# A change to a kernel

A Trainium2 kernel in raw Bass. Each change is traced through the code before it is run; then its result is given, and at the end why.

## The inputs

From the reference program:

~~~python
kernel_name = 'mk_seq_postln_d1_jaxref_r4_f91004'
_drawn_inputs = setup_inputs
def setup_inputs(seed: int=0):
    np.random.seed(seed)
    _w = jnp.asarray
    def _L0_attn_setup():
        import jax, jax.numpy as jnp
        import numpy as np
        B_SZ, L, D, N, R = (2, 512, 512, 128, 128)
        key = jax.random.key(seed)
        ks = jax.random.split(key, 8)
        s = lambda k, shape: jax.random.normal(k, shape, jnp.float32) * 0.02
        return {'x': jax.random.normal(ks[0], (B_SZ, L, D), jnp.float32), 'norm_w': jnp.ones((D,), jnp.float32), 'select_proj_w': s(ks[1], (D, D)), 'select_proj_b': jnp.zeros((D,), jnp.float32), 'select_gate': jnp.ones((D,), jnp.float32), 'x_proj_w': s(ks[2], (R + 2 * N, D)), 'dt_proj_w': s(ks[3], (D, R)), 'dt_proj_b': jnp.zeros((D,), jnp.float32), 'A_log': s(ks[4], (D, N)), 'D_param': jnp.ones((D,), jnp.float32), 'out_proj_w': s(ks[5], (D, D))}
    _L0_attn_in = _L0_attn_setup()
    def _L0_ffn_setup():
        import jax, jax.numpy as jnp
        import numpy as np
        DIM_IN = 512
        DIM_HIDDEN = 2048
        key = jax.random.key(seed)
        k_x, k_g, k_u, k_d = jax.random.split(key, 4)
        s_in = 1.0 / np.sqrt(DIM_IN)
        s_hid = 1.0 / np.sqrt(DIM_HIDDEN)
        x = jax.random.normal(k_x, (4, 512, DIM_IN), dtype=jnp.float32)
        w_gate = jax.random.uniform(k_g, (DIM_HIDDEN, DIM_IN), jnp.float32, -s_in, s_in)
        w_up = jax.random.uniform(k_u, (DIM_HIDDEN, DIM_IN), jnp.float32, -s_in, s_in)
        w_down = jax.random.uniform(k_d, (DIM_IN, DIM_HIDDEN), jnp.float32, -s_hid, s_hid)
        return {'x': x, 'w_gate': w_gate, 'w_up': w_up, 'w_down': w_down}
    _L0_ffn_in = _L0_ffn_setup()
    _d = {'L0_attn_x': _L0_attn_in['x'], 'L0_attn_norm_w': _L0_attn_in['norm_w'], 'L0_attn_select_proj_w': _L0_attn_in['select_proj_w'], 'L0_attn_select_proj_b': _L0_attn_in['select_proj_b'], 'L0_attn_select_gate': _L0_attn_in['select_gate'], 'L0_attn_x_proj_w': _L0_attn_in['x_proj_w'], 'L0_attn_dt_proj_w': _L0_attn_in['dt_proj_w'], 'L0_attn_dt_proj_b': _L0_attn_in['dt_proj_b'], 'L0_attn_A_log': _L0_attn_in['A_log'], 'L0_attn_D_param': _L0_attn_in['D_param'], 'L0_attn_out_proj_w': _L0_attn_in['out_proj_w'], 'L0_ffn_w_gate': _L0_ffn_in['w_gate'], 'L0_ffn_w_up': _L0_ffn_in['w_up'], 'L0_ffn_w_down': _L0_ffn_in['w_down']}
    _x0 = _d['L0_attn_x']
    _d['L0_attn_x'] = jax.random.normal(jax.random.fold_in(jax.random.key(seed), 1), (2, 1024, 512), dtype=_x0.dtype)
    del _x0
    return _d
def setup_inputs(seed=0):
    import zlib
    import numpy as np
    out = dict(_drawn_inputs(seed))
    spreads = {'L0_attn_norm_w': (1.0, 0.2),
     'L0_attn_select_proj_b': (0.0, 0.8),
     'L0_attn_select_gate': (1.0, 0.6),
     'L0_attn_dt_proj_b': (0.0, 0.8),
     'L0_attn_D_param': (1.0, 0.2)}
    factors = {'L0_attn_dt_proj_w': 8.0, 'L0_attn_A_log': 38.692}
    for name, (base, spread) in spreads.items():
        noise = np.random.default_rng([zlib.crc32(name.encode()), seed]).standard_normal(out[name].shape)
        drawn = base * np.exp(spread * noise) if base else spread * noise
        out[name] = jnp.asarray(drawn.astype(out[name].dtype))
    for name, factor in factors.items():
        out[name] = (out[name] * factor).astype(out[name].dtype)
    return out
~~~

## The kernel

This version passes the check below. Parts that the changes do not touch are left out, as marked.

~~~python
from contextlib import ExitStack
import concourse.bass as bass
from concourse import mybir
BATCH, SEQ, D, N, R, HID = 2, 1024, 512, 128, 128, 2048
P = 128
KB = D // P
TB = 128
CHUNKS = SEQ // TB
TC = BATCH * TB
TOK = BATCH * SEQ
HB = HID // P
XP = R + 2 * N
NV = 4
G = 4
GP = P // G
BS = 4
PAIR = 2
COLS = BATCH * BS * GP
BLOCKS = SEQ // BS
TILES_P = KB // PAIR * BLOCKS
PER_CHUNK = TB // BS
A_RING = 4
CS = 8
# ... lines 24 to 32 stand in the diff
SLOTS = 2
HB_RING = 4
TILES_14 = 3
TILES_IN_A = 16
def exp_slot(q):
    return max(4 * q - 8 * (A_RING - 1), 2 * (q - 2))
EXP_AT = {exp_slot(q): q for q in range(2, TILES_P)}
P_AT = {exp_slot(q) - (2 if exp_slot(q) > 2 * (q - 2) else 0): q for q in range(2, TILES_P)}
DEXP_AHEAD = 8
EMPTIED_BY = {"ms": "root", "sel": "gate", "xp": "xpc", "dtp": "pre", "ut": "utc", "yt": "ymc", "outp": "ln1",
              "vt": "vtc", "gu": "act", "down": "dnc", "back": "ln2"}
PARTS = {"sel": 2, "outp": 2, "gu": 2, "down": 4}
AHEAD = ("ms", "sel", "xp", "dtp", "ut")
# ... lines 46 to 52 stand in the diff
        yield from [("sel", 2 * j, 3), ("sel", 2 * j + 1, 4), ("gate", j, 1)]
    yield "mask", 0, 1
    yield "mask", 1, 3
    for j in range(2):
        yield "xs", j, 0
# ... lines 58 to 64 stand in the diff
UNITS = CHUNKS + 1
def halves(x):
# ... lines 67 to 73 stand in the diff
    for w in ws:
# ... lines 75 to 90 stand in the diff
    yield "rest", 0, 2 * wide
# ... lines 92 to 102 stand in the diff
    if c < LAST:
        threads.append([0, c + 1, list(stages_before())])
    if c == LAST:
        threads.append([2 * SLOTS * GP + 4, LAST, list(stages_behind(LAST))])
    if c > 0:
        x = c - 1 if c < CHUNKS else LAST + 1
        threads.append([0, x, list(stages_behind(x))])
    emptied, taken = 0, {}
    while threads:
        thread = min(threads, key=lambda t: t[0])
        slot, x, stages = thread
        stage, j, gap = stages[0]
        stage, star = stage.rstrip("*"), stage.endswith("*")
        first = stage in EMPTIED_BY and j % PARTS.get(stage, 1) == 0
        if first and slot < emptied:
            thread[0] = emptied
            continue
        if first:
            place = slot
            for s, _, g in stages:
                if s == EMPTIED_BY[stage]:
                    break
                place += g
            emptied = place + 1
        if stage in PIECES:
            group = -(-slot // GROUP)
            columns = 2 * P if stage in ("gm", "gp") and x >= LAST else 4 * P
            while taken.get(group, 0) + columns > 4 * P:
                group += 1
            taken[group] = taken.get(group, 0) + columns
            plan.setdefault(GROUP * group, []).append((stage, x, j))
            thread[0] = thread[0] if star else GROUP * (group + 1)
        else:
            plan.setdefault(slot, []).append((stage, x, j))
# ... lines 137 to 142 left out
def build(nc, xT, x_rows, vecs, d_row, sel_wT, xproj_wT, dt_wT, out_wT, A_log, gu_w, down_w, out_rows):
# ... lines 144 to 146 left out
    ctx = ExitStack()
    with ctx:
        def sb(name, shape):
            return ctx.enter_context(nc.sbuf_tensor(name, shape, f32))
        def ps(name, shape):
            return ctx.enter_context(nc.psum_tensor(name, shape, f32))
# ... lines 153 to 159 stand in the diff
        half = sb("half", [P, 1])
        eps_rms = sb("eps_rms", [P, 1])
        eps_ln = sb("eps_ln", [P, 1])
        vec = sb("vec", [P, NV, KB])
        half_gate = sb("half_gate", [P, KB])
        half_gate_bias = sb("half_gate_bias", [P, KB])
# ... lines 166 to 172 left out
        BCt = [sb(f"BCt{i}", [P, 2, TC]) for i in range(2)]
        dexp = sb("dexp", [P, E_RING, PAIR * BATCH, BS, GP])
        a = sb("a", [P, A_RING, BATCH, BS, D])
        u_bc = sb("u_bc", [P, U_RING, BATCH * D])
# ... lines 177 to 179 left out
        pre = sb("pre", [P, 2, TC])
        t_both = sb("t_both", [P, 2, 2, TC])
        t_exp, t_one = t_both[:, 0, :, :], t_both[:, 1, :, :]
        ut_sb = [t.rearrange("p k t -> p (k t)") for t in (t_exp, t_one)]
        rstd = sb("rstd", [P, TC])
        xp_out = rstd
# ... lines 186 to 192 stand in the diff
        sg = sb("sg", [P, HB_RING, TC])
        up = sb("up", [P, HB_RING, TC])
        w_ring = sb("w_ring", [P, W_RING, WT])
        flat_U = U[:, :, :].rearrange("p k t -> p (k t)")
        flat_sel = w_sel[:, :, :].rearrange("p k m -> p (k m)")
        flat_xp = w_xp[:, :, :].rearrange("p k m -> p (k m)")
# ... lines 199 to 202 left out
        def v(x, w):
            return flat_U[:, D:] if x == LAST else v_all[:, w, :]
        def ymodT(x, w):
            return w_dt[:, :] if x == LAST else ymodT_all[:, w, :]
        def squares(x):
            if x == LAST:
                return pre[:, :, :].rearrange("p k t -> p (k t)")
            return gated_all[:, KB:KB + 2, :, :].rearrange("p b w t -> p (b w t)")
# ... lines 211 to 226 left out
        def tile_of(x, j):
            if x == LAST:
                return tiles_14[j % TILES_14]
            if x > LAST:
                flat = a[:, :, :, :, :].rearrange("p i b t d -> p (i b t d)")
                return flat[:, j % TILES_IN_A * WT:(j % TILES_IN_A + 1) * WT]
            return w_ring[:, (TILES * x + j) % W_RING, :]
        def loaded(x, j):
            if x == LAST:
                return d_w14[j % TILES_14], 16 * (j // TILES_14 + 1)
            if x > LAST:
                return d_w15[j % TILES_IN_A], 16 * (j // TILES_IN_A + 1)
            return d_w[(TILES * x + j) % W_RING], 16 * ((TILES * x + j) // W_RING + 1)
# ... lines 240 to 243 left out
        m_ps = banks[:, G:G + BATCH, :]
# ... lines 245 to 247 left out
        d_vec, d_skips, d_wsel, d_wxp, d_wdt, d_alog, d_wout = (
            sem(s) for s in ("d_vec", "d_skips", "d_wsel", "d_wxp", "d_wdt", "d_alog", "d_wout"))
        d_x, d_us = sem("d_x"), sem("d_us")
        d_out = [sem(f"d_out{i}") for i in range(2)]
        d_xt = [sem(f"d_xt{i}") for i in range(2)]
        d_u = [sem(f"d_u{i}") for i in range(U_RING)]
        d_w = [sem(f"d_w{i}") for i in range(W_RING)]
        d_w14 = [sem(f"d_w14_{i}") for i in range(TILES_14)]
        d_w15 = [sem(f"d_w15_{i}") for i in range(TILES_IN_A)]
# ... lines 257 to 270 stand in the diff
        turns, norms = {}, {}
        for c in range(-1, CHUNKS + 1):
            if c == CHUNKS:
                first_tail = len(turns)
            for slot in sorted(plans[c]):
                for stage, x, j in plans[c][slot]:
# ... lines 277 to 283 left out
        def bank(stage, x, j):
            turn = turns[stage, x, j]
            if turn < first_scan:
                return banks_before[turn % len(banks_before)]
            if turn >= first_tail:
                return banks_behind[(turn - first_tail) % len(banks_behind)]
            return work
        def free(stage, x, j):
            turn = turns[stage, x, j]
            if turn < first_scan:
                return turn - len(banks_before) + 1
            if turn >= first_tail:
                return max(first_tail, turn - len(banks_behind) + 1)
# ... lines 297 to 302 stand in the diff
            e.dma_start(w_sel[:, :, :], sel_wT.rearrange("(k p) m -> p k m", p=P)).then_inc(d_wsel, 16)
            e.dma_start(w_xp[:, :, :], xproj_wT.rearrange("(k p) m -> p k m", p=P)).then_inc(d_wxp, 16)
            e.dma_start(w_dt[:, :], dt_wT).then_inc(d_wdt, 16)
            e.dma_start(w_out[:, :, :], out_wT.rearrange("(k p) m -> p k m", p=P)).then_inc(d_wout, 16)
            e.dma_start(d_skip[:, :], d_row.partition_broadcast(P)).then_inc(d_skips, 16)
            def x_window(x, w):
                if x == LAST:
                    e.wait_ge(s_ut, BATCH * CHUNKS)
                elif x:
                    e.wait_ge(s_outp, 2 * min(x, LAST) - 1 + w)
                e.dma_start(x_tok(x, w), x_rows[window_of(x, w)]).then_inc(d_xt[w], 16)
            for t in range(SEQ):
                c, slot = t // TB, t % U_RING
                if t % TB == 0:
                    e.wait_ge(d_us, 16 * BATCH * (c + 1))
                if t >= U_RING:
                    e.wait_ge(s_h, BATCH * (t - U_RING + 1))
                e.dma_start(u_bc[:, slot, :], u_scratch[t, :, :].rearrange("b d -> (b d)").partition_broadcast(P)
                            ).then_inc(d_u[slot], 16)
                if t % TB == TB - 16:
                    for w in halves(c if c < LAST else LAST + 1):
# ... lines 324 to 329 stand in the diff
            T, both = dt[x % 2], slice(2 * j, 2 * j + 2)
            n = 2 * x + j
            if stage == "xn":
                e.wait_ge(s_rms, x + 1)
                e.wait_ge(s_xw, KB * x + 2 * (j + 1))
                e.tensor_tensor(U[:, both, :], U[:, both, :], rstd[:, :].unsqueeze(1).to_broadcast([P, 2, TC]), ALU.mult
                                ).then_inc(s_xn, 1)
            elif stage == "xs":
                e.wait_ge(s_mask, n + 1)
                e.wait_ge(s_sel, 2 * (x + 1))
                e.tensor_tensor(U[:, both, :], U[:, both, :], T[:, both, :], ALU.mult).then_inc(s_xs, 1)
            elif stage == "c1":
                e.wait_ge(s_soft, 5 * (n + 1))
                e.tensor_tensor(t_exp, t_exp, t_one, ALU.subtract).then_inc(s_c1, 1)
            elif stage == "c2":
                e.wait_ge(s_c1, n + 1)
                e.tensor_tensor(T[:, both, :], T[:, both, :], t_exp, ALU.add).then_inc(s_c2, 1)
            elif stage == "c3":
                e.wait_ge(s_c2, n + 1)
                e.wait_ge(s_relu, n + 1)
                e.tensor_tensor(T[:, both, :], T[:, both, :], pre[:, :, :], ALU.add).then_inc(s_dt, 1)
# ... lines 351 to 377 left out
        def gpsimd(e):
# ... lines 379 to 391 left out
            def diagonals(q):
                blk, half_d = q // 2, q % 2
                c, first = blk // PER_CHUNK, BS * (blk % PER_CHUNK)
                if blk % PER_CHUNK == 0:
                    e.wait_ge(s_dt, 2 * c + half_d + 1)
                if q >= E_RING:
                    e.wait_ge(s_p, q - E_RING + 1)
                by_step = dt[c % 2][:, PAIR * half_d:PAIR * (half_d + 1), :].rearrange("p k (b t) -> p (k b) t", b=BATCH)
                shape = [P, PAIR * BATCH, BS, GP]
                e.tensor_tensor(dexp[:, q % E_RING, :, :, :],
                                spread[:, :].unsqueeze(1).unsqueeze(1).to_broadcast(shape),
                                by_step[:, :, first:first + BS].unsqueeze(3).to_broadcast(shape), ALU.mult
                                ).then_inc(s_dexp, 1)
            for q in range(DEXP_AHEAD):
                diagonals(q)
            for t in range(SEQ):
                c = t // TB
                if t % 2 == 0:
                    if t // 2 + DEXP_AHEAD < TILES_P:
                        e.wait_ge(s_m, BATCH * (t + 1))
                        diagonals(t // 2 + DEXP_AHEAD)
                else:
                    for slot in range(SLOTS * (t % TB - 1), SLOTS * (t % TB + 1)):
                        for stage, x, j in plans[c].get(slot, ()):
                            if stage in PIECES:
                                e.wait_ge(s_m, BATCH * (t + 1))
# ... lines 418 to 424 stand in the diff
            e.memset(eps_rms[:, :], 1e-6).then_inc(s_const, 1)
            e.memset(eps_ln[:, :], 1e-5).then_inc(s_const, 1)
            e.wait_ge(d_vec, 16)
            e.tensor_scalar(half_gate[:, :], sel_g, 0.5, None, ALU.mult).then_inc(s_gates, 1)
            e.wait_ge(s_gates, 1)
            e.tensor_tensor(half_gate_bias[:, :], half_gate[:, :], sel_b, ALU.mult).then_inc(s_gates, 1)
# ... lines 431 to 433 left out
            e.wait_ge(s_work, first_scan)
            e.wait_ge(s_zero, 2)
            for t in range(SEQ):
                c, blk, s, tl = t // TB, t // BS, t % BS, t % TB
                if s == 0:
                    e.wait_ge(s_exp, 2 * (blk + 1))
                for b in range(BATCH):
                    if t:
                        e.wait_ge(s_h, BATCH * (t - 1) + b + 1)
                    e.tensor_tensor(m_ps[:, b, :], a[:, blk % A_RING, b, s, :],
                                    h[:, (t - 1) % H_RING, b * D:(b + 1) * D], ALU.mult).then_inc(s_m, 1)
                e.wait_ge(d_u[t % U_RING], 16 * (t // U_RING + 1))
                if t >= H_RING:
# ... lines 447 to 458 stand in the diff
        def scalar(e):
            def log_table():
                e.preload_act_table_set("natural_log_exp_and_others")
            def before(x, stage, j):
                T = dt[x % 2]
                both = slice(2 * j, 2 * j + 2)
                if stage == "x_in":
                    if x:
# ... lines 467 to 478 stand in the diff
                    for k in range(KB):
                        e.activation(U[:, k, :], U[:, k, :], ACT.Copy, scale=norm_w[:, k:k + 1]).then_inc(s_xw, 1)
                elif stage == "root":
                    log_table()
                    e.wait_ge(s_ms, x + 1)
                    if x == 0:
                        e.wait_ge(s_const, 6)
                    else:
                        e.wait_ge(s_dtp, 2 * x)
                    e.activation(rstd[:, :], bank("ms", x, 0)[:, 0:TC], ACT.Ln, bias=eps_rms[:, :]).then_inc(s_work, 1)
                    e.wait_ge(s_work, emptied("ms", x, 0))
                    e.activation(rstd[:, :], rstd[:, :], ACT.Exp, scale=-0.5).then_inc(s_rms, 1)
                elif stage == "gate":
# ... lines 492 to 494 left out
                    for k in (2 * j, 2 * j + 1):
                        last = e.activation(T[:, k, :], bank("sel", x, j)[:, k % 2 * TC:(k % 2 + 1) * TC], ACT.Tanh,
                                            bias=half_gate_bias[:, k:k + 1], scale=half_gate[:, k:k + 1])
                    last.then_inc(s_work, 1)
                elif stage == "mask":
                    e.wait_ge(s_work, emptied("sel", x, j))
                    e.activation(T[:, both, :], T[:, both, :], ACT.Identity, bias=half[:, :], scale=0.5
                                 ).then_inc(s_mask, 1)
                elif stage == "xpc":
                    e.wait_ge(s_xp, 3 * x + j + 1)
                    if j < 2:
                        if x >= 2:
                            e.wait_ge(*((s_cz, TB // CS * (x - 1)) if j else (s_h, BATCH * TB * (x - 1))))
                        dst = BCt[x % 2][:, j, :]
                    else:
                        e.wait_ge(s_xn, 2 * (x + 1))
                        dst = xp_out[:, :]
                    e.activation(dst, bank("xp", x, j)[:, 0:TC], ACT.Copy).then_inc(s_work, 1)
                elif stage == "pre":
                    e.wait_ge(s_dtp, 2 * x + j + 1)
                    if 2 * x + j:
                        e.wait_ge(s_dt, 2 * x + j)
                    for i in range(2):
                        last = e.activation(pre[:, i, :], bank("dtp", x, j)[:, i * TC:(i + 1) * TC], ACT.Identity,
# ... lines 519 to 542 stand in the diff
                        e.wait_ge(s_u, 2 * (x + 1))
# ... lines 544 to 594 stand in the diff
                        e.wait_ge(s_dtp, 2 * CHUNKS)
                    elif x and j == halves(x)[0]:
                        e.wait_ge(s_down, 4 * KB * min(x, LAST))
                    e.activation(ymodT(x, j), bank("yt", x, j), ACT.Copy).then_inc(s_work, 1)
                elif stage == "ln1":
# ... lines 600 to 606 stand in the diff
                        e.wait_ge(s_xp, 3 * CHUNKS)
                    elif x and j == halves(x)[0]:
                        e.wait_ge(s_back, 2 * min(x, LAST))
                    e.activation(vT_of(x, j), bank("vt", x, j).rearrange("p (k t) -> p k t", k=KB), ACT.Copy
                                 ).then_inc(s_work, 1)
                elif stage == "act":
                    n, cols = HB * x + j, columns_of(x)
                    src = bank("gu", x, j)
                    gate, ring = sg[:, n % HB_RING, 0:cols], n % HB_RING
                    e.wait_ge(s_gu, n + 1)
                    if n >= HB_RING:
                        e.wait_ge(s_gated, (n - HB_RING) // 2 + 1)
                    if x == LAST and j == 0:
                        e.wait_ge(s_sel, 2 * CHUNKS)
                    e.activation(gate, src[:, 0:cols], ACT.Tanh, scale=0.5).then_inc(s_th, 1)
                    e.activation(hidden(x, j), src[:, 0:cols], ACT.Copy)
                    e.activation(up[:, ring, 0:cols], src[:, TC:TC + cols], ACT.Copy).then_inc(s_work, 1)
                    e.wait_ge(s_th, n + 1)
                    e.activation(gate, gate, ACT.Identity, bias=half[:, :], scale=0.5).then_inc(s_sg, 1)
                elif stage == "dnc":
                    e.wait_ge(s_down, 4 * (KB * x + j + 1))
# ... lines 628 to 640 stand in the diff
                start = GP - 1 + width * (blk % CZ_RING)
                e.activation(cz[:, start:start + width].rearrange("p (b t z) -> p b t z", b=BATCH, z=GP)[:, :, :, 0],
                             BCt[c % 2][:, 1, :].rearrange("p (b t) -> p b t", b=BATCH)[:, :, first:first + CS], ACT.Copy
                             ).then_inc(s_cz, 1)
            def exponents(q, src):
                blk = q // 2
                e.wait_ge(s_p, q + 1)
                if blk >= A_RING:
                    e.wait_ge(s_m, BATCH * BS * (blk - A_RING + 1))
# ... lines 650 to 655 stand in the diff
                    e.wait_ge(s_ya, w - 1)
                for half_d in range(2):
                    part = slice(half_d * PAIR * P, (half_d + 1) * PAIR * P)
                    last = e.activation(y_sb[:, w % 2, part].rearrange("p (i g j) -> p g i j", i=PAIR, g=G),
                                        y_ps[:, part].rearrange("p (g i j) -> p g i j", i=PAIR, g=G), ACT.Copy)
                last.then_inc(s_ycp, 1)
            log_table()
            for slot in sorted(plans[-1]):
                for stage, x, j in plans[-1][slot]:
                    before(x, stage, j)
                    if stage == "x_in":
                        e.wait_ge(d_alog, 16)
# ... lines 668 to 689 stand in the diff
            window(WINDOWS - 1)
            for slot in sorted(plans[CHUNKS]):
                for stage, x, j in plans[CHUNKS][slot]:
                    behind(x, stage, j)
        def tensor(e):
            def product(dst, pairs):
                for i, (w, x) in enumerate(pairs):
                    last = e.matmul(dst, w, x, start=i == 0, stop=i == len(pairs) - 1)
                return last
            def take(stage, x, j):
                count = free(stage, x, j)
                if count > 0:
                    e.wait_ge(s_work, count)
                return bank(stage, x, j)
            def before(x, stage, j):
                T = dt[x % 2]
                if stage == "ms":
                    dst = take(stage, x, j)
# ... lines 708 to 714 stand in the diff
                        e.wait_ge(d_wsel, 16)
                    e.wait_ge(s_xn, 2 * (x + 1))
                    last = product(dst[:, j % 2 * TC:(j % 2 + 1) * TC],
                                   [(w_sel[:, k, j * P:(j + 1) * P], U[:, k, :]) for k in range(KB)])
                    if j % 2:
                        last.then_inc(s_sel, 1)
                elif stage == "xp":
                    dst = take(stage, x, j)
                    if x == 0 and j == 0:
                        e.wait_ge(d_wxp, 16)
                    e.wait_ge(s_xs, 2 * (x + 1))
                    m = (1, 2, 0)[j]
                    product(dst[:, 0:TC], [(w_xp[:, k, m * P:(m + 1) * P], U[:, k, :]) for k in range(KB)]
                            ).then_inc(s_xp, 1)
                elif stage == "dtp":
                    dst = take(stage, x, j)
                    if x == 0 and j == 0:
                        e.wait_ge(d_wdt, 16)
                    e.wait_ge(s_work, emptied("xp", x, 2))
# ... lines 734 to 738 left out
                elif stage == "ut":
                    dst = take(stage, x, j)
# ... lines 741 to 748 left out
            def behind(x, stage, j):
                cols = columns_of(x)
                if stage == "yt":
                    dst = take(stage, x, j)
                    e.wait_ge(s_ya, window_of(x, j) + 1)
# ... lines 754 to 756 left out
                    last.then_inc(s_yt, 1)
                elif stage == "outp":
                    w, second = j // 2, j % 2
                    dst = (bank if second else take)(stage, x, w)
                    if x == 0 and j == 0:
                        e.wait_ge(d_wout, 16)
                    e.wait_ge(s_work, emptied("yt", x, w))
                    if second:
                        e.wait_ge(d_xt[w], 16 * (min(x, LAST) + 1))
                        for k in (2, 3):
                            e.matmul(dst, ymodT(x, w)[:, k * P:(k + 1) * P], w_out[:, k, :], start=False, stop=False)
                        e.matmul(dst, ident[:, :], x_tok(x, w), start=False, stop=True).then_inc(s_outp, 1)
                    else:
                        for k in (0, 1):
# ... lines 771 to 777 stand in the diff
                    last.then_inc(s_vt, 1)
                elif stage == "gu":
                    hb, g = j // 2, j % 2
                    gu = tile_of(x, hb).rearrange("p (g k m) -> p g k m", g=2, k=KB)
                    dst = (bank if g else take)(stage, x, hb)
                    if j == 0:
                        e.wait_ge(s_work, emptied("vt", x, halves(x)[-1]))
                    if g == 0:
                        e.wait_ge(*loaded(x, hb))
                    last = product(dst[:, g * TC:g * TC + cols], [(gu[:, g, k, :], vT(x)[:, k, :]) for k in range(KB)])
                    if g:
                        last.then_inc(s_gu, 1)
                elif stage == "down":
                    m, part, sub = j // 4, j % 4 // 2, j % 2
                    tile = tile_of(x, HB + 2 * m + part).rearrange("p (b m) -> p b m", b=HB // 2)
                    dst = (bank if j % 4 else take)(stage, x, m)[:, 0:cols]
                    if sub == 0:
                        e.wait_ge(*loaded(x, HB + 2 * m + part))
                    for i in range(HB // 4):
                        hb = part * (HB // 2) + sub * (HB // 4) + i
                        if m == 0:
                            e.wait_ge(s_gated, HB // 2 * x + hb // 2 + 1)
# ... lines 800 to 802 left out
                elif stage == "back":
                    dst = take(stage, x, j)
# ... lines 805 to 811 left out
            def exponents(q, dst):
# ... lines 813 to 815 left out
                for i in range(PAIR):
                    for g in range(G):
                        rows = slice(g * GP, (g + 1) * GP)
# ... lines 819 to 865 left out
def kernel(L0_attn_x, L0_attn_norm_w, L0_attn_select_proj_w, L0_attn_select_proj_b, L0_attn_select_gate,
# ... lines 867 to 871 left out
    def T(w):
# ... lines 873 to 899 left out
    rows = r.results[0]["out_rows"].reshape(WINDOWS, 2, BATCH, GP, D).transpose(2, 0, 3, 1, 4)
    return np.ascontiguousarray(rows).reshape(BATCH, SEQ, D)
~~~

## The check

Each version is built for the chip and then run in the instruction-level simulator with its race detector on. The run must end, and the outputs must be finite and agree with the reference within bounds. A version can fail by a data race, a semaphore race, a deadlock, NaN or inf, wrong values, a read of memory that it has not written, or a refusal by the build. The simulator fills memory that was never written with NaN and refuses most reads of bytes that still belong to an earlier tile.

## Change 1, to the kernel above

~~~diff
--- before.py
+++ after.py
@@ -24,9 +24,10 @@
 WIN = 2 * GP
 WINDOWS = SEQ // WIN
 H_RING = 6
-U_RING = 5
-E_RING = 4
-CZ_RING = 3
+U_RING = 6
+Z_AHEAD = 2
+E_RING = 3
+CZ_RING = 2
 W_RING = 2
 WT = 2 * KB * P
 TILES = HB + 2 * KB
@@ -46,7 +47,7 @@
 PIECES = ("xn", "xs", "c1", "c2", "c3", "c4", "xd", "ya", "gm", "gp")
 GROUP = 2 * SLOTS
 def stages_before():
-    yield from [("x_in", 0, 6), ("sq", 0, 4), ("ms", 0, 4), ("root", 0, 4)]
+    yield from [("x_in", 0, 6), ("sq", 0, 2), ("sq", 1, 2), ("ms", 0, 4), ("root", 0, 4)]
     for j in range(2):
         yield "xn", j, 0
     for j in range(2):
@@ -58,7 +59,7 @@
     for m in range(3):
         yield from [("xp", m, 4), ("xpc", m, 1)]
     for j in range(2):
-        yield from [("dtp", j, 3), ("pre", j, 1), ("soft", j, 7), ("c1", j, 0), ("c2", j, 0), ("c3", j, 0), ("c4", j, 0)]
+        yield from [("dtp", j, 3), ("pre", j, 2), ("soft", 3 * j, 2), ("soft", 3 * j + 1, 3), ("soft", 3 * j + 2, 2), ("c1", j, 0), ("c2", j, 0), ("c3", j, 0), ("c4", j, 0)]
     for b in range(BATCH):
         yield from [("ut", b, 3), ("utc", b, 1)]
 LAST = CHUNKS - 1
@@ -67,7 +68,7 @@
     return (0, 1) if x < LAST else (x - LAST,)
 def stages_behind(x):
     both, ws, wide = x < LAST, halves(x), int(x < LAST - 1)
-    ahead = W_RING if both else (TILES_14 if x == LAST else HB)
+    ahead = W_RING if both else TILES_14
     if x <= LAST:
         for j in range(ahead):
             yield "tile", j, 0
@@ -75,16 +76,13 @@
         yield from [("xd", w, 0), ("ya", w, 0)] if w == ws[0] else [("xd*", w, 0), ("ya*", w, 0)]
     for w in ws:
         yield from [("yt", w, 2 + wide), ("ymc", w, 2)]
-        if x == UNITS - 1:
-            for j in range(TILES_IN_A - TILES_IN_A // A_RING, HB):
-                yield "tile", j, 0
-        yield from [("outp", 2 * w, 3), ("outp", 2 * w + 1, 3 + wide), ("ln1", w, 2 * w if both else 4)]
+        yield from [("outp", 2 * w, 3), ("outp", 2 * w + 1, 3 + wide), ("ln1", w, 2), ("ln1b", w, 2 * w if both else 2)]
     for w in ws:
         yield from [("vt", w, 3), ("vtc", w, 2)]
     first, second = (2, 2 + wide) if both else (0, 2)
     for hb in range(HB):
         yield from [("gu", 2 * hb, first), ("gu", 2 * hb + 1, second), ("act", hb, 1)]
-        if hb + ahead < TILES:
+        if hb + ahead < TILES and x <= LAST:
             yield "tile", hb + ahead, 0
         if hb % 2:
             yield from [("gm*", hb // 2, 0), ("gp*", hb // 2, 0)]
@@ -92,11 +90,11 @@
     for m in range(KB):
         for q in range(4):
             yield "down", 4 * m + q, (2 + q % 2 * wide if both else 1)
-            if q % 2 and HB + ahead + 2 * m + q // 2 < TILES:
+            if q % 2 and HB + ahead + 2 * m + q // 2 < TILES and x <= LAST:
                 yield "tile", HB + ahead + 2 * m + q // 2, 0
         yield "dnc", m, 1
     for w in ws:
-        yield from [("back", w, 3 + wide), ("ln2", w, 1 + wide)]
+        yield from [("back", w, 3 + wide), ("ln2", w, 1 + wide), ("ln2b", w, 0)]
 def timetable(c):
     plan = {}
     threads = []
@@ -153,7 +151,7 @@
         def sem(name):
             return ctx.enter_context(nc.semaphore(name))
         ident = sb("ident", [P, P])
-        mean_mat = sb("mean_mat", [P, P])
+        mean_col = sb("mean_col", [P, 1])
         spread = sb("spread", [P, GP])
         one = sb("one", [P, 1])
         minus_one = sb("minus_one", [P, 1])
@@ -186,7 +184,7 @@
         y_sb = sb("y_sb", [P, 2, D])
         x_tok_all = sb("x_tok", [P, 2, D])
         v_all = sb("v", [P, 2, D])
-        stat = sb("stat", [P, 8])
+        stat = sb("stat", [P, 2, 5])
         vT_all = sb("vT", [P, KB, 2, P])
         gated_all = sb("gated", [P, HB, 2, P])
         ymodT_all = gated_all[:, 0:KB, :, :].rearrange("p (w b) x t -> p w (b x t)", w=2)
@@ -257,14 +255,14 @@
         s_const, s_ident, s_zero, s_spread, s_gates, s_A = (
             sem(s) for s in ("s_const", "s_ident", "s_zero", "s_spread", "s_gates", "s_A"))
         s_work = sem("s_work")
-        s_dexp, s_p, s_exp, s_cz, s_m, s_h, s_y, s_ycp = (
-            sem(s) for s in ("s_dexp", "s_p", "s_exp", "s_cz", "s_m", "s_h", "s_y", "s_ycp"))
+        s_dexp, s_p, s_exp, s_cz, s_z, s_m, s_h, s_y, s_ycp = (
+            sem(s) for s in ("s_dexp", "s_p", "s_exp", "s_cz", "s_z", "s_m", "s_h", "s_y", "s_ycp"))
         s_sq, s_xw, s_ms, s_rms, s_xn, s_sel, s_mask, s_xs, s_xp, s_dtp = (
             sem(s) for s in ("s_sq", "s_xw", "s_ms", "s_rms", "s_xn", "s_sel", "s_mask", "s_xs", "s_xp", "s_dtp"))
         s_soft, s_relu, s_c1, s_c2, s_dt, s_u, s_ut = (
             sem(s) for s in ("s_soft", "s_relu", "s_c1", "s_c2", "s_dt", "s_u", "s_ut"))
-        s_xd, s_ya, s_yt, s_outp, s_ln, s_vt, s_gu, s_th, s_sg, s_gm, s_gated, s_down, s_back = (
-            sem(s) for s in ("s_xd", "s_ya", "s_yt", "s_outp", "s_ln", "s_vt", "s_gu", "s_th", "s_sg", "s_gm",
+        s_xd, s_ya, s_yt, s_outp, s_ln_a, s_ln_b, s_vt, s_gu, s_th, s_sg, s_gm, s_gated, s_down, s_back = (
+            sem(s) for s in ("s_xd", "s_ya", "s_yt", "s_outp", "s_ln_a", "s_ln_b", "s_vt", "s_gu", "s_th", "s_sg", "s_gm",
                              "s_gated", "s_down", "s_back"))
         norm_w, sel_b, sel_g, dt_b = (vec[:, i, :] for i in range(NV))
         plans = {c: timetable(c) for c in range(-1, CHUNKS + 1)}
@@ -297,6 +295,15 @@
             return turn
         def emptied(stage, x, j):
             return turns[stage, x, j] + 1
+        def place_free(e, x, j, ahead):
+            gone = j - ahead
+            if gone < HB:
+                e.wait_ge(s_gu, HB * x + gone + 1)
+            else:
+                e.wait_ge(s_down, 4 * KB * x + 2 * (gone - HB) + 2)
+        def weights(e, x, j):
+            src = gu_w[j] if j < HB else down_w[(j - HB) // 2, (j - HB) % 2]
+            e.dma_start(tile_of(x, j), src).then_inc(loaded(x, j)[0], 16)
         def sync(e):
             e.dma_start(A[:, :, :], A_log.rearrange("(k p) n -> p k n", p=P)).then_inc(d_alog, 16)
             e.dma_start(vec[:, :, :], vecs).then_inc(d_vec, 16)
@@ -324,6 +331,12 @@
                         x_window(c if c < LAST else LAST + 1, w)
                 if t == LAST * TB + 16:
                     x_window(LAST, 0)
+            for j in range(TILES):
+                if j < TILES_IN_A:
+                    e.wait_ge(s_m, BATCH * BS * (BLOCKS - A_RING + j // (TILES_IN_A // A_RING) + 1))
+                else:
+                    place_free(e, LAST + 1, j, TILES_IN_A)
+                weights(e, LAST + 1, j)
             for w in range(2):
                 e.wait_ge(d_out[w], 16 * CHUNKS)
         def piece_before(e, x, stage, j):
@@ -418,7 +431,7 @@
                             piece_before(e, x, stage, j)
                             piece_behind(e, x, stage, j)
         def vector(e):
-            e.memset(mean_mat[:, :], 1.0 / D).then_inc(s_const, 1)
+            e.memset(mean_col[:, :], 1.0 / D).then_inc(s_const, 1)
             e.memset(one[:, :], 1.0).then_inc(s_const, 1)
             e.memset(minus_one[:, :], -1.0).then_inc(s_const, 1)
             e.memset(half[:, :], 0.5).then_inc(s_const, 1)
@@ -447,12 +460,12 @@
                     e.wait_ge(s_y, t - H_RING + 1)
                 if tl == 0:
                     e.wait_ge(s_work, emptied("xp", c, 0))
-                for b in range(BATCH):
-                    e.wait_ge(s_m, BATCH * t + b + 1)
-                    part = slice(b * D, (b + 1) * D)
-                    e.scalar_tensor_tensor(h[:, t % H_RING, part], u_bc[:, t % U_RING, part],
-                                           BCt[c % 2][:, 0, b * TB + tl:b * TB + tl + 1], m_ps[:, b, :], ALU.mult, ALU.add
-                                           ).then_inc(s_h, 1)
+                e.wait_ge(s_m, BATCH * t + 1)
+                e.scalar_tensor_tensor(h[:, t % H_RING, 0:D], u_bc[:, t % U_RING, 0:D], BCt[c % 2][:, 0, tl:tl + 1],
+                                       m_ps[:, 0, :], ALU.mult, ALU.add).then_inc(s_h, 1)
+                e.wait_ge(s_m, BATCH * t + 2)
+                e.wait_ge(s_z, t + 1)
+                e.tensor_tensor(h[:, t % H_RING, D:], m_ps[:, 1, :], u_bc[:, t % U_RING, D:], ALU.add).then_inc(s_h, 1)
             for slot in sorted(plans[CHUNKS]):
                 for stage, x, j in plans[CHUNKS][slot]:
                     piece_behind(e, x, stage, j)
@@ -467,12 +480,13 @@
                         e.wait_ge(s_ut, BATCH * x)
                     e.dma_start(U[:, :, :], xT[:, x * TC:(x + 1) * TC].rearrange("(k p) t -> p k t", p=P)
                                 ).then_inc(d_x, 16)
-                elif stage == "sq":
+                elif stage == "sq" and j == 0:
                     e.wait_ge(d_x, 16 * (x + 1))
                     if x >= 2:
                         e.wait_ge(s_dexp, 2 * PER_CHUNK * (x - 1))
                         e.wait_ge(s_u, 2 * (x - 1))
                     e.activation(T[:, :, :], U[:, :, :], ACT.Square).then_inc(s_sq, 1)
+                elif stage == "sq":
                     e.wait_ge(s_sq, x + 1)
                     if x == 0:
                         e.wait_ge(d_vec, 16)
@@ -519,24 +533,30 @@
                                             bias=dt_b[:, 2 * j + i:2 * j + i + 1])
                     last.then_inc(s_work, 1)
                 elif stage == "soft":
-                    n = 5 * (2 * x + j)
-                    log_table()
-                    e.wait_ge(s_work, emptied("dtp", x, j))
-                    if 2 * x + j:
-                        e.wait_ge(s_c2, 2 * x + j)
-                    if x and j == 0:
-                        e.wait_ge(d_us, 16 * BATCH * x)
-                    e.activation(t_exp, pre[:, :, :], ACT.Abs).then_inc(s_soft, 1)
-                    e.wait_ge(s_soft, n + 1)
-                    e.activation(pre[:, :, :], pre[:, :, :], ACT.Relu).then_inc(s_relu, 1)
-                    e.activation(t_exp, t_exp, ACT.Exp, scale=-1.0).then_inc(s_soft, 1)
-                    e.wait_ge(s_soft, n + 2)
-                    if j == 0:
-                        e.wait_ge(s_xs, 2 * (x + 1))
-                    e.activation(T[:, both, :], t_exp, ACT.Ln, bias=one[:, :]).then_inc(s_soft, 1)
-                    e.activation(t_one, t_exp, ACT.Identity, bias=one[:, :]).then_inc(s_soft, 1)
-                    e.wait_ge(s_soft, n + 4)
-                    e.activation(t_one, t_one, ACT.Identity, bias=minus_one[:, :]).then_inc(s_soft, 1)
+                    half_d, part = j // 3, j % 3
+                    both = slice(2 * half_d, 2 * half_d + 2)
+                    n = 5 * (2 * x + half_d)
+                    if part == 0:
+                        e.wait_ge(s_work, emptied("dtp", x, half_d))
+                        if 2 * x + half_d:
+                            e.wait_ge(s_c2, 2 * x + half_d)
+                        if x and half_d == 0:
+                            e.wait_ge(d_us, 16 * BATCH * x)
+                        e.activation(t_exp, pre[:, :, :], ACT.Abs).then_inc(s_soft, 1)
+                        e.wait_ge(s_soft, n + 1)
+                        e.activation(pre[:, :, :], pre[:, :, :], ACT.Relu).then_inc(s_relu, 1)
+                    elif part == 1:
+                        log_table()
+                        e.activation(t_exp, t_exp, ACT.Exp, scale=-1.0).then_inc(s_soft, 1)
+                        e.wait_ge(s_soft, n + 2)
+                        if half_d == 0:
+                            e.wait_ge(s_xs, 2 * (x + 1))
+                        e.activation(T[:, both, :], t_exp, ACT.Ln, bias=one[:, :]).then_inc(s_soft, 1)
+                    else:
+                        e.wait_ge(s_soft, n + 3)
+                        e.activation(t_one, t_exp, ACT.Identity, bias=one[:, :]).then_inc(s_soft, 1)
+                        e.wait_ge(s_soft, n + 4)
+                        e.activation(t_one, t_one, ACT.Identity, bias=minus_one[:, :]).then_inc(s_soft, 1)
                 elif stage == "utc":
                     e.wait_ge(s_ut, BATCH * x + j + 1)
                     if j == 0:
@@ -544,51 +564,41 @@
                     e.activation(ut_sb[j], bank("ut", x, j), ACT.Copy).then_inc(s_work, 1)
                     e.wait_ge(s_work, emptied("ut", x, j))
                     e.dma_start(u_scratch[x * TB:(x + 1) * TB, j, :], ut_sb[j]).then_inc(d_us, 16)
-            def layer_norm(src, turn, x, w, n):
-                rows = v(x, w)
-                e.activation(rows, src, ACT.Identity, accum_out=stat[:, 0:1]).then_inc(s_work, 1)
+            def center(src, turn, x, w, n):
+                rows, st = v(x, w), stat[:, n % 2, :]
+                e.activation(rows, src, ACT.Identity, accum_out=st[:, 0:1]).then_inc(s_work, 1)
                 e.wait_ge(s_work, turn)
-                e.activation(stat[:, 1:2], stat[:, 0:1], ACT.Copy, scale=-1.0 / D).then_inc(s_ln, 1)
-                e.wait_ge(s_ln, 6 * n + 1)
-                e.activation(rows, rows, ACT.Identity, bias=stat[:, 1:2]).then_inc(s_ln, 1)
-                e.wait_ge(s_ln, 6 * n + 2)
-                e.activation(squares(x), rows, ACT.Square, accum_out=stat[:, 2:3]).then_inc(s_ln, 1)
+                e.activation(st[:, 1:2], st[:, 0:1], ACT.Copy, scale=-1.0 / D).then_inc(s_ln_a, 1)
+                e.wait_ge(s_ln_a, 3 * n + 1)
+                e.activation(rows, rows, ACT.Identity, bias=st[:, 1:2]).then_inc(s_ln_a, 1)
+                e.wait_ge(s_ln_a, 3 * n + 2)
+                e.activation(squares(x), rows, ACT.Square, accum_out=st[:, 2:3]).then_inc(s_ln_a, 1)
+            def normalize(x, w, n):
+                rows, st = v(x, w), stat[:, n % 2, :]
                 log_table()
-                e.wait_ge(s_ln, 6 * n + 3)
-                e.activation(stat[:, 3:4], stat[:, 2:3], ACT.Ln, scale=1.0 / D, bias=eps_ln[:, :]).then_inc(s_ln, 1)
-                e.wait_ge(s_ln, 6 * n + 4)
-                e.activation(stat[:, 4:5], stat[:, 3:4], ACT.Exp, scale=-0.5).then_inc(s_ln, 1)
-                e.wait_ge(s_ln, 6 * n + 5)
-                e.activation(rows, rows, ACT.Copy, scale=stat[:, 4:5]).then_inc(s_ln, 1)
-            def place_free(x, j, ahead):
-                gone = j - ahead
-                if gone < HB:
-                    e.wait_ge(s_gu, HB * x + gone + 1)
-                else:
-                    e.wait_ge(s_down, 4 * KB * x + 2 * (gone - HB) + 2)
+                e.wait_ge(s_ln_a, 3 * n + 3)
+                e.activation(st[:, 3:4], st[:, 2:3], ACT.Ln, scale=1.0 / D, bias=eps_ln[:, :]).then_inc(s_ln_b, 1)
+                e.wait_ge(s_ln_b, 3 * n + 1)
+                e.activation(st[:, 4:5], st[:, 3:4], ACT.Exp, scale=-0.5).then_inc(s_ln_b, 1)
+                e.wait_ge(s_ln_b, 3 * n + 2)
+                e.activation(rows, rows, ACT.Copy, scale=st[:, 4:5]).then_inc(s_ln_b, 1)
             def behind(x, stage, j):
                 if stage == "tile":
                     if x < LAST:
                         if j >= W_RING:
-                            place_free(x, j, W_RING)
+                            place_free(e, x, j, W_RING)
                         elif x:
-                            place_free(x - 1, TILES + j, W_RING)
-                    elif x == LAST:
-                        if j == 0:
-                            e.wait_ge(s_xp, 3 * CHUNKS)
-                        elif j == 1:
-                            e.wait_ge(s_dexp, 2 * PER_CHUNK * LAST)
-                            e.wait_ge(s_u, 2 * LAST)
-                        elif j == 2:
-                            e.wait_ge(d_us, 16 * BATCH * CHUNKS)
-                        else:
-                            place_free(x, j, TILES_14)
-                    elif j < TILES_IN_A:
-                        e.wait_ge(s_m, BATCH * BS * (BLOCKS - A_RING + j // (TILES_IN_A // A_RING) + 1))
+                            place_free(e, x - 1, TILES + j, W_RING)
+                    elif j == 0:
+                        e.wait_ge(s_xp, 3 * CHUNKS)
+                    elif j == 1:
+                        e.wait_ge(s_dexp, 2 * PER_CHUNK * LAST)
+                        e.wait_ge(s_u, 2 * LAST)
+                    elif j == 2:
+                        e.wait_ge(d_us, 16 * BATCH * CHUNKS)
                     else:
-                        place_free(x, j, TILES_IN_A)
-                    src = gu_w[j] if j < HB else down_w[(j - HB) // 2, (j - HB) % 2]
-                    e.dma_start(tile_of(x, j), src).then_inc(loaded(x, j)[0], 16)
+                        place_free(e, x, j, TILES_14)
+                    weights(e, x, j)
                 elif stage == "ymc":
                     e.wait_ge(s_yt, window_of(x, j) + 1)
                     if x == LAST:
@@ -600,7 +610,9 @@
                     e.wait_ge(s_outp, window_of(x, j) + 1)
                     if x == LAST:
                         e.wait_ge(s_dt, 2 * CHUNKS)
-                    layer_norm(bank("outp", x, j), emptied("outp", x, j), x, j, norms[stage, x, j])
+                    center(bank("outp", x, j), emptied("outp", x, j), x, j, norms["ln1", x, j])
+                elif stage == "ln1b":
+                    normalize(x, j, norms["ln1", x, j])
                 elif stage == "vtc":
                     e.wait_ge(s_vt, window_of(x, j) + 1)
                     if x == LAST:
@@ -628,13 +640,15 @@
                     e.activation(vT(x)[:, j, :], bank("down", x, j)[:, 0:columns_of(x)], ACT.Copy).then_inc(s_work, 1)
                 elif stage == "ln2":
                     e.wait_ge(s_back, window_of(x, j) + 1)
-                    layer_norm(bank("back", x, j), emptied("back", x, j), x, j, norms[stage, x, j])
-                    e.wait_ge(s_ln, 6 * (norms[stage, x, j] + 1))
+                    center(bank("back", x, j), emptied("back", x, j), x, j, norms["ln2", x, j])
+                elif stage == "ln2b":
+                    normalize(x, j, norms["ln2", x, j])
+                    e.wait_ge(s_ln_b, 3 * (norms["ln2", x, j] + 1))
                     e.dma_start(out_rows[window_of(x, j)], v(x, j)).then_inc(d_out[j], 16)
             def columns(blk):
                 c, first = CS * blk // TB, CS * blk % TB
                 if first == 0:
-                    e.wait_ge(s_work, emptied("xp", c, 0))
+                    e.wait_ge(s_work, emptied("xp", c, 1))
                 if blk >= CZ_RING:
                     e.wait_ge(s_y, CS * (blk - CZ_RING + 1))
                 width = GP * BATCH * CS
@@ -650,6 +664,13 @@
                 dst = a[:, blk % A_RING, :, :, q % 2 * PAIR * P:(q % 2 + 1) * PAIR * P]
                 e.activation(dst.rearrange("p b t (x j) -> p x (b t) j", j=GP),
                              src.rearrange("p g (i r j) -> p (g i) r j", i=PAIR, j=GP), ACT.Exp, scale=-1.0).then_inc(s_exp, 1)
+            def scaled(t):
+                c, tl = t // TB, t % TB
+                if tl == 0:
+                    e.wait_ge(s_work, emptied("xp", c, 0))
+                e.wait_ge(d_u[t % U_RING], 16 * (t // U_RING + 1))
+                row = u_bc[:, t % U_RING, D:]
+                e.activation(row, row, ACT.Copy, scale=BCt[c % 2][:, 0, TB + tl:TB + tl + 1]).then_inc(s_z, 1)
             def window(w):
                 e.wait_ge(s_y, WIN * (w + 1))
                 if w >= 2:
@@ -668,22 +689,21 @@
                         e.activation(A[:, :, :], A[:, :, :], ACT.Exp).then_inc(s_A, 1)
             e.wait_ge(s_zero, 1)
             columns(0)
-            columns(1)
             for q in range(2):
                 exponents(q, (p_ps, banks[:, G:, :])[q])
+            for t in range(Z_AHEAD):
+                scaled(t)
             for t in range(SEQ):
                 c = t // TB
                 if t >= WIN and t % WIN == 2:
                     window(t // WIN - 1)
-                if t % CS == 5 and t // CS + 2 < SEQ // CS:
-                    columns(t // CS + 2)
-                if t % BS == 1 and t > SEQ - BS * A_RING + BS:
-                    gone = t // BS - (BLOCKS - A_RING) - 1
-                    for j in range(TILES_IN_A // A_RING):
-                        behind(LAST + 1, "tile", gone * (TILES_IN_A // A_RING) + j)
+                if t % CS == 4 and t // CS + 1 < SEQ // CS:
+                    columns(t // CS + 1)
                 for i in range(SLOTS):
                     if SLOTS * t + i in EXP_AT:
                         exponents(EXP_AT[SLOTS * t + i], p_ps)
+                    if i == 0 and t + Z_AHEAD < SEQ:
+                        scaled(t + Z_AHEAD)
                     for stage, x, j in plans[c].get(SLOTS * (t % TB) + i, ()):
                         behind(x, stage, j)
                         before(x, stage, j)
@@ -708,7 +728,7 @@
                     if x == 0:
                         e.wait_ge(s_const, 6)
                     e.wait_ge(s_sq, x + 1)
-                    product(dst[:, 0:TC], [(mean_mat[:, :], T[:, k, :]) for k in range(KB)]).then_inc(s_ms, 1)
+                    product(dst[:, 0:TC], [(mean_col[:, :].to_broadcast([P, P]), T[:, k, :]) for k in range(KB)]).then_inc(s_ms, 1)
                 elif stage == "sel":
                     dst = (bank if j % 2 else take)(stage, x, j // 2)
                     if x == 0 and j == 0:
@@ -771,7 +791,7 @@
                             e.matmul(dst, ymodT(x, w)[:, k * P:(k + 1) * P], w_out[:, k, :], start=k == 0, stop=False)
                 elif stage == "vt":
                     dst = take(stage, x, j)
-                    e.wait_ge(s_ln, 6 * (norms["ln1", x, j] + 1))
+                    e.wait_ge(s_ln_b, 3 * (norms["ln1", x, j] + 1))
                     for k in range(KB):
                         last = e.matmul(dst[:, k * P:(k + 1) * P], v(x, j)[:, k * P:(k + 1) * P], ident[:, :], start=True,
                                         stop=True)
~~~

### Trace

1. Hunks in order.
- Rings: U_RING 5→6, Z_AHEAD=2, E_RING 4→3, CZ_RING 3→2 (u_bc, dexp, cz).
- Schedule: `sq` splits in two, `soft` in three, `ln1`/`ln2` gain `ln1b`/`ln2b`; `tile` stages only for x <= LAST.
- Buffers: `mean_mat` becomes `mean_col` [P,1]; `stat` becomes [P,2,5].
- Semaphores: `s_z` is new; `s_ln` becomes `s_ln_a`, `s_ln_b`.
- Sync: `place_free` and `weights` are shared helpers; sync loads the tiles of LAST+1 after its u loop.
- Vector: batch 1 of h becomes `tensor_tensor` on a pre-scaled u row.
- Scalar: soft parts, `center`/`normalize`, `columns` wait and timing, `scaled`.
- Tensor: broadcast weights for `ms`, `vt` waits on `s_ln_b`.

2. u_bc, data. `scaled(t)` waits `d_u[t % U_RING]`, multiplies columns D: in place by `BCt[c % 2][:, 0, TB + tl]`, and increments `s_z`. The old b=1 term used column `b * TB + tl`, so the product is the same. Vector's b=0 op reads 0:D, disjoint. The b=1 op waits `s_z >= t + 1`; ACT is FIFO, so that count means row t is done. It takes one PSUM input (`m_ps[:, 1, :]`) and one SBUF input, legal by the Trainium skill's PSUM page.

3. u_bc, reuse. Is the slot refilled while ACT still writes? Sync waits `s_h >= BATCH * (t - U_RING + 1)`; for t=6 that is 2, both ops of step 0, and the second followed `s_z` 1. No refill can overtake ACT. BCt row 0 is likewise guarded: `xpc` j=0 waits `s_h` at 256(x-1), which covers every `scaled` of chunk x-2.

4. Can ACT hang on `d_u`? At iteration t it needs DMA t+2, which needs h up to t-4, whose `scaled` rows were issued by iteration t-6. Before the loop, `scaled(0)` and `scaled(1)` need `d_us` 32, from plans[-1], already issued. At t=126 of a chunk, row 128 needs `utc` of the next chunk before slot 252 on the same engine.

5. Timetable, middle chunk, run by hand from the gaps: ms at 12, xn groups 5 and 6, sel at 30 and 38, xs groups 13 and 14, xp at 61, 66, 71, dtp0 at 76, its c1..c4 at groups 22, 23, 24, 27. dtp1 is at 115 and soft at 120, 122, 125; gm/gp pieces push its c1..c4 to groups 34, 37, 40, 43. ut follows from 176, so utc is done at 186, well below 252. c3 at slot 160 also precedes gpsimd's `s_dt` wait at t=112 (slot 224).

6. Does the behind thread still fit 256 slots? Its wide gaps add up to 202 including 8 at the start; the before thread occupies the bank at most 5+16+15+8+8 = 52. The last `ln2b` is at 254 at worst.
In chunk LAST, LAST-1 alone would end at 168; LAST starts at 132, takes yt 142, outp 154, vt 170, gu 178 to 226, down to 246, back 246, `ln2b` 250. It wins ties by list order, so the second back of LAST-1 falls at 250, ln2 at 253, `ln2b` at 254. That is still inside.

7. E_RING=3. `diagonals(q)` waits `s_p >= q - 2`. The initial loop ends with q=7, needing 5: product q=4, placed at slot 4, t=2, and its dexp is already issued. At gpsimd t=0, q=8 needs product 5 at slot 6 (t=3). Tile 8 itself is wanted at slot 12, t=6, so no cycle. Steady state: at t, q=t/2+8 needs product t/2+5 at slot about 2t-6, step t-3, while the new tile is wanted at about t+3. Six tiles of distance cannot exceed the wait because `s_p` itself gates the overwrite.

8. CZ_RING=2. `columns(k+1)` at t=8k+4 waits `s_y >= 8*k`, so block k-1, the former occupant, is read out. `window` at t%64==2 already asks for y through t-3, so asking for 8k at 8k+4 is a looser demand. For the write positions, width is 16*32=512 and nonzeros sit every 32; a 32-wide reading window of one block ends before the next block's first nonzero. `columns` copies BCt row 1, and `emptied("xp", c, 1)` is the matching event since j=1 writes row 1. The size of cz is in unprinted lines.

9. Soft parts. Other ACT work now runs between them; could it touch t_exp, t_one or pre? The next `pre` waits `s_dt`, and ut_sb aliases t_both only in the later `utc`. Counts: Abs n+1, Exp n+2, Ln n+3, Identity n+4 and n+5; `c1` waits 5(n+1), unchanged. The Exp at part 1 follows the same part 0 whose `s_soft` n+1 wait was already met. T is overwritten by Ln after `s_xs`. `log_table()` stands directly before Exp and Ln; Abs, Relu and Identity are fillers of every set by the Trainium skill's ScalarE page.
The split `sq` keeps `s_sq` x+1 before U is rescaled.

10. Layer norm. `center` makes three `s_ln_a` increments, `normalize` three `s_ln_b`. Waits 3n+1, 3n+2, 3n+3 on a, and 3n+1, 3n+2 on b, line up with the order if normalizations follow centers in order. From step 6 no center falls between another's pair (160/162, 249/250, 253/254). stat has two rows anyway. vt waits 3(n+1) on b, the final scaled rows; the output DMA does too. Each bank's release is still the first `s_work` increment.
No `d_out` guard on rewriting v is printed, before or after; it lies in unprinted lines and is not judged.

11. LAST+1 weights on sync. Tiles 0..15 wait `s_m` 8*(252 + j//4 + 1): block 252+i sits in ring slot i, and tiles 4i..4i+3 fill exactly that slot. The m reads also prove the exponents were written. Tiles 16..23 wait `s_gu` 128+gone+1, so PE has consumed the previous tile and its `d_w15` count. The sync loop's last u DMA needs h 1017, which needs nothing later in that queue. No ACT `tile` stage for LAST+1 remains, so nothing loads twice.

12. `mean_col[:, :].to_broadcast([P, P])` is a stationary operand with column step 0, every entry 1/D: same values as the matrix. Partitions still step one row in dim 0. `s_const` still reaches 6.
Space: +4096 for u_bc, −2048 for dexp, −508 for mean, +8 for stat, and −2048 if cz follows its constant: a net −500 bytes.

13. No fault appears. The riskiest new access is ACT's in-place write to u_bc, closed by `e.wait_ge(s_z, t + 1)` ahead of the reader and the `s_h` wait ahead of the refill. The remaining doubts are the step-0 weights and the unprinted cz lines. A pass is expected.

Verdict before the run: it passes the check (chance of passing: 83 in 100).

### Result

The version deadlocked.

~~~text
DeadlockException: Deadlock detected!
simulate(): machine quiescent with 17 timeline(s) still parked — deadlock:
  core 0 I-20359: parked on SemWait { wait: SyncWait { sync_type: semaphore, id: 151, ant_name: Some("s_z"), wait_mode: sem_ge_imm, wait_value: Some(1024), wait_reg: None }, receive_overhead_ns: 7 }
  core 0 I-2172: parked on SemWait { wait: SyncWait { sync_type: semaphore, id: 180, ant_name: Some("s_gu"), wait_mode: sem_ge_imm, wait_value: Some(129), wait_reg: None }, receive_overhead_ns: 0 }
  core 0 I-34950: parked on SemWait { wait: SyncWait { sync_type: semaphore, id: 146, ant_name: Some("s_work"), wait_mode: sem_ge_imm, wait_value: Some(299), wait_reg: None }, receive_overhead_ns: 12 }
  core 0 I-35268: parked on SemWait { wait: SyncWait { sync_type: semaphore, id: 96, ant_name: Some("barrier_Pool_Activation_PE_DVE_SP_gather"), wait_mode: sem_ge_imm, wait_value: Some(4), wait_reg: None }, receive_overhead_ns: 8 }
  core 0 I-8597: parked on SemWait { wait: SyncWait { sync_type: semaphore, id: 186, ant_name: Some("s_back"), wait_mode: sem_ge_imm, wait_value: Some(15), wait_reg: None }, receive_overhead_ns: 8 }
[cut]
~~~

## Trying a fix

Scalar is parked on `s_back` 15, which is `window_of(x, j) + 1` for LAST's `ln2`, while vector wants `s_z` 1024. `s_work` 299 is very likely tensor's `take` for the second `back` of LAST-1. The `ln1`/`ln1b` gaps make LAST-1 reach its downs three slots later. Recounted, LAST then wins the ties at 142, 154 and 170. LAST-1's backs fall at 174 and, after losing every tie from 178, at 250; LAST's falls at 246. So LAST's `back` is the fourteenth increment, and the fifteenth waits for the bank that LAST's `ln2` must empty. Before the change the second back stood at 175. A repair can restore window order. Giving LAST-1 every tie ends at 259, outside the chunk.

~~~diff
--- before.py
+++ after.py
@@ -108,5 +108,5 @@
     emptied, taken = 0, {}
     while threads:
-        thread = min(threads, key=lambda t: t[0])
+        thread = min(threads, key=lambda t: (t[0], t[2][0][0] != "back"))
         slot, x, stages = thread
         stage, j, gap = stages[0]
~~~

A `back` now wins a tie. LAST-1's backs fall at 170 and 178, with LAST's `vt` at 174 between them; LAST's gu runs from 182 to 230, its downs to 250, then `back` 250, `ln2` 253, `ln2b` 254, inside 256. Counts again follow windows, and no normalization pair interleaves. Middle chunks finish their before thread well ahead of any `back`, so they should not move. The tail, with sync's weight loads, has not run to its end and may hide a second fault. Chance of passing: 77 in 100.

The patched version passed the check.

The run confirms that with the order of the backs restored the program ends with right values; the patched version was not run on a chip. The patch cures this schedule and gives up no part of the change, but it only breaks ties and enforces no order: `s_back`, `s_outp`, `s_vt` and `s_down` still rest on the gaps.

## Why change 1 failed

A wait on a counter shared by two threads assumes an issue order, and here only the timetable supplies it: `min(threads, key=lambda t: t[0])` breaks ties by list position, with LAST listed first. Before the change, the shorter gaps alone protected the count. The waits are circular in the code, and the Trainium skill's hang page lists unsatisfiable waits as a cause, so a chip would hang too (not run).

The trace in hindsight. Step 6 held the fault and passed over it. It put LAST's tail at "down to 246, back 246" and then "the second back of LAST-1 falls at 250", but asked only whether everything fits in 256 slots. The printed `e.wait_ge(s_back, window_of(x, j) + 1)` shows that issue order across the two threads matters as well.

Step 10 repeated the pairs 249/250 and 253/254 and checked only that no center falls inside another pair. Step 4 tested ACT's new `scaled` work against `d_u` and `d_us`, and step 11 followed sync's waits; neither asked whether the stages before them finish. Step 13's "No fault appears" was therefore wrong. Its doubts, the step-0 weights and cz, were not what failed, and the patched version passed with both unchanged. Step 7's "Six tiles of distance" was a slip that did not decide the run: the product waited for, t/2+5, and the new tile, t/2+8, are three tiles apart.

To carry over. When a change alters the timing of a schedule that interleaves two units, list the order of each stage that increments a shared counter and compare it with the index that the wait counts by, not only with the slot limit.
